# A change to a kernel

A Trainium2 kernel in Tile for eight cores. Each change is traced through the code before it is run; then its result is given, and at the end why.

## The reference

~~~python
import numpy as np
import jax
import jax.numpy as jnp
def _softmax(x, axis=-1):
    return jax.nn.softmax(x, axis=axis)
def _gelu(x):
    return jax.nn.gelu(x, approximate=True)
def _silu(x):
    return jax.nn.silu(x)
def _sigmoid(x):
    return jax.nn.sigmoid(x)
def _layernorm(x, axis=-1, eps=1e-05):
    m = jnp.mean(x, axis=axis, keepdims=True)
    v = jnp.var(x, axis=axis, keepdims=True)
    return (x - m) / jnp.sqrt(v + eps)
def _scatter_add(tgt, idx, src, axis=0):
    return tgt.at[idx].add(src)
def _segment_sum(src, seg, n):
    return jax.ops.segment_sum(src, seg, n)
kernel_name = 'mk_seq_postln_d1_jaxref_r4_0efc3c'
def setup_float32(seed: int=0):
    np.random.seed(seed)
    _w = jnp.asarray
    def _L0_attn_setup():
        import jax, jax.numpy as jnp
        import numpy as np
        key = jax.random.key(0)
        ks = jax.random.split(key, 6)
        B, T, D, N = (8, 1024, 256, 16)
        s = 0.02
        return {'x': jax.random.normal(ks[0], (B, T, D), jnp.float32), 'Wd': jax.random.normal(ks[1], (D, D), jnp.float32) * s, 'bd': jnp.zeros((D,), jnp.float32), 'Wb': jax.random.normal(ks[2], (D, N), jnp.float32) * s, 'bb': jnp.zeros((N,), jnp.float32), 'Wc': jax.random.normal(ks[3], (D, N), jnp.float32) * s, 'bc': jnp.zeros((N,), jnp.float32), 'Wo': jax.random.normal(ks[4], (D, D), jnp.float32) * s, 'bo': jnp.zeros((D,), jnp.float32), 'A': jax.random.normal(ks[5], (D, N), jnp.float32) * 0.01}
    _L0_attn_in = _L0_attn_setup()
    def _L0_ffn_setup():
        import jax, jax.numpy as jnp
        import numpy as np
        B, S, H, I, E = (2, 1024, 256, 128, 8)
        key = jax.random.key(0)
        ks = jax.random.split(key, 5)
        scale_h = 1.0 / np.sqrt(H)
        scale_i = 1.0 / np.sqrt(I)
        return {'hidden_states': jax.random.normal(ks[0], (B, S, H), dtype=jnp.float32), 'gate_w': jax.random.normal(ks[1], (E, H), dtype=jnp.float32) * scale_h, 'w_gate': jax.random.normal(ks[2], (E, I, H), dtype=jnp.float32) * scale_h, 'w_up': jax.random.normal(ks[3], (E, I, H), dtype=jnp.float32) * scale_h, 'w_down': jax.random.normal(ks[4], (E, H, I), dtype=jnp.float32) * scale_i}
    _L0_ffn_in = _L0_ffn_setup()
    _d = {'L0_attn_x': _L0_attn_in['x'], 'L0_attn_Wd': _L0_attn_in['Wd'], 'L0_attn_bd': _L0_attn_in['bd'], 'L0_attn_Wb': _L0_attn_in['Wb'], 'L0_attn_bb': _L0_attn_in['bb'], 'L0_attn_Wc': _L0_attn_in['Wc'], 'L0_attn_bc': _L0_attn_in['bc'], 'L0_attn_Wo': _L0_attn_in['Wo'], 'L0_attn_bo': _L0_attn_in['bo'], 'L0_attn_A': _L0_attn_in['A'], 'L0_ffn_gate_w': _L0_ffn_in['gate_w'], 'L0_ffn_w_gate': _L0_ffn_in['w_gate'], 'L0_ffn_w_up': _L0_ffn_in['w_up'], 'L0_ffn_w_down': _L0_ffn_in['w_down']}
    _x0 = _d['L0_attn_x']
    _d['L0_attn_x'] = jax.random.normal(jax.random.fold_in(jax.random.key(0), 1), (4, 1024, 256), dtype=_x0.dtype)
    del _x0
    return _d
def reference_float32(L0_attn_x, L0_attn_Wd, L0_attn_bd, L0_attn_Wb, L0_attn_bb, L0_attn_Wc, L0_attn_bc, L0_attn_Wo, L0_attn_bo, L0_attn_A, L0_ffn_gate_w, L0_ffn_w_gate, L0_ffn_w_up, L0_ffn_w_down):
    def _L0_attn_ref(x, Wd, bd, Wb, bb, Wc, bc, Wo, bo, A):
        import jax, jax.numpy as jnp
        import numpy as np
        delta = jax.nn.softplus(x @ Wd + bd)
        dbar = jnp.mean(delta, axis=-1, keepdims=True)
        Bt = x @ Wb + bb
        Ct = x @ Wc + bc
        sA = jax.nn.sigmoid(jnp.mean(A, axis=0))
        a = 1.0 - dbar
        b = dbar * Bt * sA
        def step(h, ab):
            at, bt = ab
            h = h * at + bt
            return (h, h)
        h0 = jnp.zeros((x.shape[0], A.shape[1]), x.dtype)
        _, hs = jax.lax.scan(step, h0, (jnp.swapaxes(a, 0, 1), jnp.swapaxes(b, 0, 1)))
        hs = jnp.swapaxes(hs, 0, 1)
        y = jnp.sum(hs * Ct, axis=-1, keepdims=True) * x
        return y @ Wo + bo
    def _L0_ffn_ref(hidden_states, gate_w, w_gate, w_up, w_down):
        import jax, jax.numpy as jnp
        import numpy as np
        B, S, H, I, E = (2, 1024, 256, 128, 8)
        b, s, h = hidden_states.shape
        x = hidden_states.reshape(-1, h)
        logits = x @ gate_w.T
        top_v = jnp.max(logits, axis=-1)
        sel = jnp.argmax(logits, axis=-1)
        rw = jax.nn.sigmoid(top_v)
        out = jnp.zeros_like(x)
        n_exp = gate_w.shape[0]
        for e in range(n_exp):
            mask = (sel == e).astype(x.dtype)
            xs = x * (rw * mask)[:, None]
            g = xs @ w_gate[e].T
            u = xs @ w_up[e].T
            out = out + u * jax.nn.silu(g) @ w_down[e].T
        return out.reshape(b, s, h)
    x = L0_attn_x
    x = _layernorm(x + _L0_attn_ref(x, L0_attn_Wd, L0_attn_bd, L0_attn_Wb, L0_attn_bb, L0_attn_Wc, L0_attn_bc, L0_attn_Wo, L0_attn_bo, L0_attn_A), axis=-1)
    x = _layernorm(x + _L0_ffn_ref(x, L0_ffn_gate_w, L0_ffn_w_gate, L0_ffn_w_up, L0_ffn_w_down), axis=-1)
    return x
_drawn_inputs = setup_float32
def setup_float32(seed=0):
    import zlib
    import numpy as np
    out = dict(_drawn_inputs(seed))
    spreads = {'L0_attn_bd': (0.0, 0.1),
     'L0_attn_bb': (0.0, 0.1),
     'L0_attn_bc': (0.0, 0.1),
     'L0_attn_bo': (0.0, 0.1)}
    factors = {}
    for name, (base, spread) in spreads.items():
        noise = np.random.default_rng([zlib.crc32(name.encode()), seed]).standard_normal(out[name].shape)
        drawn = base * np.exp(spread * noise) if base else spread * noise
        out[name] = jnp.asarray(drawn.astype(out[name].dtype))
    for name, factor in factors.items():
        out[name] = (out[name] * factor).astype(out[name].dtype)
    return out
def setup_inputs():
    return {k: jnp.asarray(v).astype(jnp.bfloat16) for k, v in setup_float32(0).items()}
def reference(**inputs):
    out = reference_float32(**{k: v.astype(jnp.float32) for k, v in inputs.items()})
    return jax.tree.map(lambda v: v.astype(jnp.bfloat16), out)
~~~

## The kernel

This version passes the check below.

~~~python
import math
from concourse import bass, mybir
from concourse.masks import make_identity
from concourse.libnrt import logical_to_physical_core_id, get_dma_mask_from_physical, PhysicalAddress
BF = mybir.dt.bfloat16
F32 = mybir.dt.float32
U32 = mybir.dt.uint32
ACT = mybir.ActivationFunctionType
OP = mybir.AluOpType
AX = mybir.AxisListType
ET = mybir.EngineType
T = 512
D = 256
N = 16
E = 8
I = 128
EPS = 1e-5
BIG = 1e30
def input_shard_spec():
    return {"L0_attn_x": (("core_a", "core_b"), None, None)}
def kernel(tc, ins, outs):
    nc = tc.nc
    out = outs[0]
    x = ins["L0_attn_x"]
    Wd, bd = ins["L0_attn_Wd"], ins["L0_attn_bd"]
    Wb, bb = ins["L0_attn_Wb"], ins["L0_attn_bb"]
    Wc, bc = ins["L0_attn_Wc"], ins["L0_attn_bc"]
    Wo, bo, A = ins["L0_attn_Wo"], ins["L0_attn_bo"], ins["L0_attn_A"]
    gw = ins["L0_ffn_gate_w"]
    w_gate, w_up, w_down = ins["L0_ffn_w_gate"], ins["L0_ffn_w_up"], ins["L0_ffn_w_down"]
    def mm(o, l, r, start=True, stop=True):
        nc.tensor.matmul(o, l, r, start=start, stop=stop)
    V, S, G = nc.vector, nc.scalar, nc.gpsimd
    row = lambda h: h[:].rearrange("(a d) -> a d", a=1)
    kp = lambda h: h[:, :].rearrange("(k p) d -> p k d", p=128)
    with tc.sbuf_pool(name="sb", bufs=1) as sb, tc.psum_pool(name="ps", bufs=1) as ps:
        def st(shape, dt, name):
            return sb.tile(shape, dt, name=name)
        bank = [ps.tile([128, 512], F32, name=f"bank{i}") for i in range(8)]
        xT = st([128, 2, 2 * T], BF, "xT")
        WoT = st([128, 2, D], BF, "WoT")
        x_tok = st([128, 4, D], BF, "x_tok")
        wgT = st([128, 2, E * I], BF, "wgT")
        wuT = st([128, 2, E * I], BF, "wuT")
        wdT = st([128, E * D], BF, "wdT")
        Wd_sb = st([128, 2, D], BF, "Wd_sb")
        Wo_sb = st([128, 2, D], BF, "Wo_sb")
        Wb_sb = st([128, 2, N], BF, "Wb_sb")
        A_sb = st([128, 2, N], BF, "A_sb")
        gw_sb = st([E, D], BF, "gw_sb")
        rbd = st([1, D], BF, "rbd")
        rbb = st([1, N], BF, "rbb")
        boB = st([128, D], BF, "boB")
        bcB = st([128, N], BF, "bcB")
        Wsm = st([128, 2, 32], BF, "Wsm")
        with tc.manual_schedule(engines={ET.PE, ET.DVE, ET.Activation, ET.Pool, ET.SP}):
            H = T // 2
            nc.sync.dma_start_transpose(out=xT[:, :, 0:T], in_=x[0][0:T])
            nc.scalar.dma_start(out=Wd_sb[:], in_=kp(Wd))
            nc.sync.dma_start_transpose(out=xT[:, :, T:2 * T], in_=x[0][T:2 * T])
            nc.scalar.dma_start(out=Wo_sb[:], in_=kp(Wo))
            nc.sync.dma_start_transpose(out=WoT[:], in_=Wo[:, :])
            pid = nc.sync.partition_id()
            nc.sync.dma_start(out=x_tok[:], in_=x[0][bass.ds((pid % 2) * T, T)].rearrange("(c p) d -> p c d", p=128))
            nc.sync.dma_start_transpose(out=wgT[:], in_=w_gate[:, :, :].rearrange("e i h -> (e i) h"))
            nc.sync.dma_start_transpose(out=wuT[:], in_=w_up[:, :, :].rearrange("e i h -> (e i) h"))
            nc.sync.dma_start_transpose(out=wdT[:].rearrange("p (o r) -> p o r", o=1), in_=w_down[:, :, :].rearrange("e h i -> (e h) i"))
            nc.gpsimd.dma_start(out=rbd[:], in_=row(bd))
            nc.gpsimd.dma_start(out=gw_sb[:], in_=gw[:, :])
            nc.gpsimd.dma_start(out=Wb_sb[:], in_=kp(Wb))
            nc.gpsimd.dma_start(out=rbb[:], in_=row(bb))
            identF = st([128, 128], F32, "identF")
            make_identity(nc, identF[:])
            nc.gpsimd.dma_start(out=A_sb[:], in_=kp(A))
            nc.gpsimd.dma_start(out=boB[:], in_=row(bo).to_broadcast([128, D]))
            nc.gpsimd.dma_start(out=Wsm[:, :, 0:N], in_=kp(Wc))
            nc.gpsimd.dma_start(out=bcB[:], in_=row(bc).to_broadcast([128, N]))
            warm = st([128, 256], F32, "warm")
            V.memset(warm[:], 0.0)
            tiny = st([128, 1], F32, "tiny")
            V.memset(tiny[:], 0.0)
            tiny2 = st([128, 2], F32, "tiny2")
            S.activation(tiny2[:, 0:1], tiny[:], ACT.Softplus)
            one = st([1, T], BF, "one")
            V.memset(one[:], 1.0)
            negD = st([128, N], BF, "negD")
            V.memset(negD[:], -1.0 / D)
            mhalf = st([128, 4], F32, "mhalf")
            V.memset(mhalf[:], -0.5)
            econ = st([N, 1], F32, "econ")
            V.memset(econ[:], math.e)
            warmb = warm[:].bitcast(BF)
            for i in range(6):
                mm(bank[7][:, :], warmb[:, 0:128], warmb[:, :])
            flagsrc = st([N, 2], F32, "flagsrc")
            V.memset(flagsrc[:, 0:1], 0.0)
            V.memset(flagsrc[:, 1:2], 1.0)
            iota8 = st([128, E], F32, "iota8")
            for e in range(E):
                V.memset(iota8[:, e:e + 1], float(e))
            vp = nc.vector.partition_id()
            flag = st([N, 1], F32, "flag")
            V.tensor_copy(flag[:], flagsrc[:, bass.ds(vp % 2, 1)])
            vown = (vp % 2) * T
            bB1, bB2 = bank[6], bank[7]
            pb, sm = bank[5], bank[1]
            bdT = st([128, 2], F32, "bdT")
            bbT = st([N, 1], F32, "bbT")
            for k in range(2):
                mm(bB1[:, k:k + 1], rbd[:, k * 128:(k + 1) * 128], one[:, 0:1])
            V.tensor_copy(bdT[:], bB1[:, 0:2])
            gsum = st([E, 1], F32, "gsum")
            gmean = st([E, 1], F32, "gmean")
            gwc = st([E, D], F32, "gwc")
            V.tensor_reduce(gsum[:], gw_sb[:], AX.X, OP.add)
            V.tensor_scalar(gmean[:], gsum[:], 1.0 / D, None, op0=OP.mult)
            ident = st([128, 128], BF, "ident")
            V.tensor_copy(ident[:], identF[:])
            V.tensor_scalar(gwc[:], gw_sb[:], gmean[:], None, op0=OP.subtract)
            sp0 = st([128, 2, T], BF, "sp0")
            sp1 = st([128, 2, T], BF, "sp1")
            def delta(banks, toks):
                for k in range(2):
                    for j in range(2):
                        mm(banks[k][:, :], Wd_sb[:, j, k * 128:(k + 1) * 128], xT[:, j, toks], j == 0, j == 1)
            def soft(bk, sp, k, sl):
                S.activation(sp[:, k, sl], bk[:, sl], ACT.Softplus, bias=bdT[:, k:k + 1], scale=1.0)
            def asum(dst, sp, off, n):
                mm(dst, one[:, 0:N], one[:, 0:n], True, False)
                for k in range(2):
                    mm(dst, negD[:, :], sp[:, k, off], False, k == 1)
            delta(bank[0:2], slice(0, T))
            for hh in range(2):
                for k in range(2):
                    soft(bank[k], sp0, k, slice(hh * H, hh * H + H))
            mm(bB2[0:N, 0:1], rbb[:, :], one[:, 0:1])
            V.tensor_scalar(bbT[:], bB2[0:N, 0:1], -1.0, None, op0=OP.mult)
            for j in range(2):
                mm(bB1[0:N, :], Wb_sb[:, j, :], xT[:, j, 0:T], j == 0, j == 1)
            nB = st([N, 2, T], F32, "nB")
            V.tensor_scalar(nB[:, 0, :], bB1[0:N, :], -1.0, bbT[:], op0=OP.mult, op1=OP.add)
            delta(bank[2:4], slice(T, 2 * T))
            for k in range(2):
                soft(bank[2 + k], sp1, k, slice(0, T))
            a0, a1, a2 = bank[4][0:N, 0:H], bank[0][0:N, 0:H], bank[4][0:N, :]
            asum(a0, sp0, slice(0, H), H)
            for k in range(2):
                nc.tensor.transpose(pb[:, 16 + k * 8:24 + k * 8], gwc[:, k * 128:(k + 1) * 128], identF[0:E, 0:E])
            for k in range(2):
                mm(pb[:, 48 + k:49 + k], boB[0:1, k * 128:(k + 1) * 128], one[:, 0:1])
            for k in range(2):
                mm(pb[0:N, 64:65], A_sb[:, k, :], negD[:, 0:1], k == 0, k == 1)
            for j in range(2):
                mm(bB2[0:N, :], Wb_sb[:, j, :], xT[:, j, T:2 * T], j == 0, j == 1)
            asum(a1, sp0, slice(H, T), H)
            S.activation(nB[:, 1, 0:128], bB2[0:N, 0:128], ACT.Identity, bias=bbT[:], scale=-1.0)
            S.activation(nB[:, 1, 128:T], bB2[0:N, 128:T], ACT.Identity, bias=bbT[:], scale=-1.0)
            S.activation(tiny2[:, 1:2], tiny[:], ACT.Silu)
            h1 = st([N, T], F32, "h1")
            h2 = st([N, T], F32, "h2")
            b1 = st([N, T], F32, "b1")
            b2 = st([N, T], F32, "b2")
            ownT = st([128, 2, T], BF, "ownT")
            If = st([N, 2, N], F32, "If")
            sA = st([N, 1], F32, "sA")
            nmA = st([N, 1], F32, "nmA")
            eA = st([N, 1], F32, "eA")
            eA1 = st([N, 1], F32, "eA1")
            Wlo = st([128, 2, 16], BF, "Wlo")
            boT = st([128, 2], BF, "boT")
            bog = st([128, E], F32, "bog")
            ghi = Wsm[:, :, 16:24]
            pg = pb[:, 16:32].rearrange("p (k e) -> p k e", k=2)
            pw = pb[:, 32:48].rearrange("p (k e) -> p k e", k=2)
            V.scalar_tensor_tensor(b1[:, 0:H], a0, -1.0, nB[:, 0, 0:H], op0=OP.add, op1=OP.mult)
            V.tensor_copy(ghi, pg)
            V.tensor_tensor_scan(h1[:, 0:H], a0, b1[:, 0:H], 0.0, OP.mult, OP.add)
            V.tensor_tensor(Wlo[:, :, 0:8], pg, ghi, op=OP.subtract)
            V.tensor_copy(boT[:], pb[:, 48:50])
            V.tensor_copy(nmA[:], pb[0:N, 64:65])
            V.scalar_tensor_tensor(b1[:, H:T], a1, -1.0, nB[:, 0, H:T], op0=OP.add, op1=OP.mult)
            V.tensor_copy(ownT[:], xT[:, :, bass.ds(vown, T)])
            V.tensor_tensor_scan(h1[:, H:T], a1, b1[:, H:T], h1[:, H - 1:H], OP.mult, OP.add)
            G.tensor_tensor(eA[:], econ[:], nmA[:], op=OP.pow)
            for d in range(2):
                n = 0
                for o in range(2):
                    for r in (Wsm[:, o, 16:24], Wlo[:, o, 0:8]):
                        mm(pb[:, 32 + d * 8:40 + d * 8], WoT[:, o, d * 128:(d + 1) * 128], r, n == 0, n == 3)
                        n += 1
            n = 0
            for k in range(2):
                for r in (Wsm[:, k, 16:24], Wlo[:, k, 0:8]):
                    mm(pb[:, 56:64], boT[:, k:k + 1].to_broadcast([128, 128]), r, n == 0, n == 3)
                    n += 1
            V.tensor_copy(Wsm[:, :, 24:32], pw)
            V.tensor_copy(bog[:], pb[:, 56:64])
            V.tensor_tensor(Wlo[:, :, 8:16], pw, Wsm[:, :, 24:32], op=OP.subtract)
            V.tensor_scalar(eA1[:], eA[:], 1.0, None, op0=OP.add)
            V.reciprocal(sA[:], eA1[:])
            asum(a2, sp1, slice(0, T), T)
            zv = lambda c: bank[2 + c // 2][:, (c % 2) * 256:(c % 2 + 1) * 256]
            def zmm(c):
                for j in range(2):
                    mm(zv(c), ownT[:, j, c * 128:(c + 1) * 128], Wo_sb[:, j, :], j == 0, j == 1)
            zmm(0)
            zmm(1)
            for c in range(4):
                for j in range(2):
                    l = ownT[:, j, c * 128:(c + 1) * 128]
                    mm(sm[:, c * 32:(c + 1) * 32], l, Wsm[:, j, :], j == 0, False)
                    mm(sm[:, c * 32 + 16:c * 32 + 32], l, Wlo[:, j, :], False, j == 1)
            zmm(2)
            zmm(3)
            def scan2(t0, t1, mid=()):
                tk = slice(t0, t1)
                V.scalar_tensor_tensor(b2[:, tk], a2[:, tk], -1.0, nB[:, 1, tk], op0=OP.add, op1=OP.mult)
                for f in mid:
                    f()
                init = h1[:, T - 1:T] if t0 == 0 else h2[:, t0 - 1:t0]
                V.tensor_tensor_scan(h2[:, tk], a2[:, tk], b2[:, tk], init, OP.mult, OP.add)
            def mk_if():
                V.tensor_scalar(If[:, 1, :], identF[0:N, 0:N], flag[:], sA[:], op0=OP.mult, op1=OP.mult)
            scan2(0, 128, [mk_if])
            V.scalar_tensor_tensor(If[:, 0, :], identF[0:N, 0:N], sA[:], If[:, 1, :], op0=OP.mult, op1=OP.subtract)
            sms = st([128, 4, 32], F32, "sms")
            V.tensor_copy(sms[:], sm[:, 0:128].rearrange("p (c f) -> p c f", c=4))
            Cb = st([128, 4, N], F32, "Cb")
            lx = st([128, 4, E], F32, "lx")
            def bcast(ap, n):
                return ap.unsqueeze(1).to_broadcast([128, 4, n])
            V.tensor_tensor(Cb[:], sms[:, :, 0:N], bcast(bcB[:], N), op=OP.add)
            xb = st([128, 4, D], F32, "xb")
            for c in range(4):
                G.tensor_tensor(xb[:, c, :], x_tok[:, c, :], boB[:], op=OP.add)
            hps = sm[:, 128:192]
            s = st([128, 4], F32, "s")
            v = st([128, 4, D], BF, "v")
            mv = st([128, 4, 2], F32, "mv")
            rh = st([128, 4], F32, "rh")
            rstd = st([128, 4], F32, "rstd")
            xsT = st([128, 4, 2, 128], BF, "xsT")
            mine = st([128, 4, D], BF, "mine")
            recv = st([128, 8, 4, D], BF, "recv")
            lg = st([128, 4, E], F32, "lg")
            mx = st([128, 4, 8], F32, "mx")
            ix = st([128, 4, 8], U32, "ix")
            ixf = st([128, 4], F32, "ixf")
            nb = st([128, 4, E], BF, "nb")
            th = st([128, 4], F32, "th")
            r = st([128, 4], F32, "r")
            xs = st([128, 4, D], BF, "xs")
            bn = st([128, 4, 6], F32, "bn")
            vr = st([128, 4], F32, "vr")
            jk = st([128, N], F32, "jk")
            zs = st([128, 4, D], F32, "zs")
            def ch_hps(c):
                mm(hps[:, c * N:(c + 1) * N], h1[:, c * 128:(c + 1) * 128], If[:, 0, :], True, False)
                mm(hps[:, c * N:(c + 1) * N], h2[:, c * 128:(c + 1) * 128], If[:, 1, :], False, True)
            def ch_s(c):
                V.tensor_tensor_reduce(jk[:], hps[:, c * N:(c + 1) * N], Cb[:, c, :], 1.0, 0.0, OP.mult, OP.add, s[:, c:c + 1])
            def ch_v_dve(c):
                V.scalar_tensor_tensor(v[:, c, :], zv(c), s[:, c:c + 1], xb[:, c, :], op0=OP.mult, op1=OP.add)
            def ch_v_act(c):
                S.activation(zs[:, c, :], zv(c), ACT.Identity, scale=s[:, c:c + 1])
                G.tensor_tensor(v[:, c, :], zs[:, c, :], xb[:, c, :], op=OP.add)
            def ch_bn(c):
                V.bn_stats(bn[:, c, :], v[:, c, :])
            def ch_ag(c):
                V.bn_aggr(mv[:, c, :], bn[:, c, :])
            def ch_vr(c):
                V.tensor_scalar(vr[:, c:c + 1], mv[:, c, 1:2], 4.0, 4.0 * EPS, op0=OP.mult, op1=OP.add)
            def ch_pow(c0, n):
                G.tensor_tensor(rh[:, c0:c0 + n], vr[:, c0:c0 + n], mhalf[:, 0:n], op=OP.pow)
            def ch_lg(c):
                V.scalar_tensor_tensor(lg[:, c, :], sms[:, c, 24:32], s[:, c:c + 1], lx[:, c, :], op0=OP.mult, op1=OP.add)
            def ch_mx(c):
                V.max(mx[:, c, :], lg[:, c, :])
            def ch_ix(c):
                V.max_index(ix[:, c, :], mx[:, c, :], lg[:, c, :])
            def ch_ixf(c):
                V.tensor_copy(ixf[:, c:c + 1], ix[:, c, 0:1])
            def ch_nb(c):
                V.tensor_scalar(nb[:, c, :], iota8[:], ixf[:, c:c + 1], -BIG, op0=OP.not_equal, op1=OP.mult)
            def ch_tanh(c):
                S.activation(th[:, c:c + 1], mx[:, c, 0:1], ACT.Tanh, scale=rh[:, c:c + 1])
            def ch_r(c):
                V.scalar_tensor_tensor(r[:, c:c + 1], th[:, c:c + 1], 1.0, rh[:, c:c + 1], op0=OP.add, op1=OP.mult)
            def ch_xs(c):
                V.tensor_scalar(xs[:, c, :], v[:, c, :], mv[:, c, 0:1], r[:, c:c + 1], op0=OP.subtract, op1=OP.mult)
            def ch_T(c):
                for k in range(2):
                    mm(sm[:, 256 + k * 128:384 + k * 128], xs[:, c, k * 128:(k + 1) * 128], ident[:])
                S.activation(xsT[:, c, :, :], sm[:, 256:512].rearrange("p (k t) -> p k t", k=2), ACT.Identity)
            gu_banks = [(bank[4], bank[6]), (bank[5], bank[7])]
            acc_bank = [bank[0], bank[2], bank[0], bank[2]]
            hs = {}
            def gu(k):
                c, g = k // 2, k % 2
                ub, gb = gu_banks[(k + 1) % 2]
                for e in range(4):
                    ee = 4 * g + e
                    oo = gb[:, e * 128:(e + 1) * 128]
                    for j in range(2):
                        mm(oo, wgT[:, j, ee * 128:(ee + 1) * 128], xsT[:, c, j, :], j == 0, False)
                    mm(oo, nb[:, c, ee:ee + 1].to_broadcast([128, 128]), ident[:], False, True)
                for e in range(4):
                    ee = 4 * g + e
                    for j in range(2):
                        mm(ub[:, e * 128:(e + 1) * 128], wuT[:, j, ee * 128:(ee + 1) * 128], xsT[:, c, j, :], j == 0, j == 1)
                sg = st([128, 512], BF, f"sg{k}")
                S.activation(sg[:], gb[:, :], ACT.Silu)
                hs[k] = (st([128, 512], BF, f"h{k}"), sg, ub)
            def hmul(k):
                h, sg, ub = hs[k]
                V.tensor_tensor(h[:], ub[:, :], sg[:], op=OP.mult)
            def down(k):
                c, g = k // 2, k % 2
                for e in range(4):
                    ee = 4 * g + e
                    mm(acc_bank[c][:, 0:256], hs[k][0][:, e * 128:(e + 1) * 128], wdT[:, ee * 256:(ee + 1) * 256], ee == 0, ee == 7)
            o = st([128, 4, D], F32, "o")
            bnf = st([128, 4, 6], F32, "bnf")
            m2 = st([128, 4, 2], F32, "m2")
            vrf = st([128, 4], F32, "vrf")
            r2 = st([128, 4], F32, "r2")
            nm2 = st([128, 4], F32, "nm2")
            def ln_a(c):
                V.scalar_tensor_tensor(o[:, c, :], v[:, c, :], rstd[:, c:c + 1], acc_bank[c][:, 0:256], op0=OP.mult, op1=OP.add)
                V.bn_stats(bnf[:, c, :], o[:, c, :])
                V.bn_aggr(m2[:, c, :], bnf[:, c, :])
                V.tensor_scalar(vrf[:, c:c + 1], m2[:, c, 1:2], EPS, None, op0=OP.add)
                G.tensor_tensor(r2[:, c:c + 1], vrf[:, c:c + 1], mhalf[:, 0:1], op=OP.pow)
            def ln_b(c, on_act):
                if on_act:
                    V.scalar_tensor_tensor(nm2[:, c:c + 1], m2[:, c, 0:1], -1.0, r2[:, c:c + 1], op0=OP.mult, op1=OP.mult)
                    S.activation(mine[:, c, :], o[:, c, :], ACT.Identity, bias=nm2[:, c:c + 1], scale=r2[:, c:c + 1])
                else:
                    V.tensor_scalar(mine[:, c, :], o[:, c, :], m2[:, c, 0:1], r2[:, c:c + 1], op0=OP.subtract, op1=OP.mult)
            def ms(r0, r1):
                G.memset(recv[:, r0:r1].rearrange("p a b c -> p (a b c)").bitcast(F32), 0.0)
            ch_hps(0); ch_s(0)
            V.tensor_tensor(lx[:], sms[:, :, 16:24], bcast(bog[:], E), op=OP.add)
            ch_v_dve(0); ch_lg(0); ch_bn(0); ch_mx(0); ch_ag(0); ch_ix(0); ch_vr(0); ch_pow(0, 1)
            scan2(128, 256, [lambda: ch_ixf(0)]); ch_nb(0); ch_hps(1); ch_tanh(0)
            ch_s(1)
            ch_r(0); ch_xs(0); ch_T(0)
            ch_v_dve(1); ch_lg(1); ch_bn(1); ch_mx(1); ch_ag(1); ch_ix(1); ch_vr(1); ch_pow(1, 1)
            ch_ixf(1); ch_tanh(1)
            gu(0)
            scan2(256, 512, [lambda: ch_nb(1)]); ch_hps(2); ch_hps(3)
            ch_r(1); ch_xs(1); hmul(0); ch_T(1)
            ch_s(2); ch_s(3); ch_v_act(2); ch_v_act(3)
            gu(1)
            ch_lg(2); ch_lg(3); ch_mx(2); ch_mx(3); ch_ix(2); ch_ix(3)
            V.tensor_copy(ixf[:, 2:4], ix[:, 2:4, 0])
            ch_nb(2); ch_nb(3)
            hmul(1); down(0)
            ch_bn(2); ch_bn(3); ch_ag(2); ch_ag(3)
            V.tensor_scalar(vr[:, 2:4], mv[:, 2:4, 1], 4.0, 4.0 * EPS, op0=OP.mult, op1=OP.add)
            ch_pow(2, 2); ch_tanh(2); ch_tanh(3)
            gu(2)
            V.tensor_scalar(rstd[:, 0:2], rh[:, 0:2], 2.0, None, op0=OP.mult)
            down(1)
            hmul(2)
            ch_r(2); ch_r(3); ch_xs(2); ch_xs(3); ch_T(2)
            V.tensor_scalar(rstd[:, 2:4], rh[:, 2:4], 2.0, None, op0=OP.mult)
            ms(1, 4); ms(4, 8)
        of = out[:, :, :].rearrange("a b c -> (a b) c").rearrange("(r c p) d -> p r c d", r=8, p=128)
        with tc.collective(replica_groups=[list(range(8))], shared_outs=[recv[:]], sems=4) as cc:
            def send(w, c0, c1):
                sem = cc.sems[w]
                for arm in tc.SwitchCoreId([ET.Pool], n=512):
                    rk = arm.logical % 8
                    base = arm.logical - rk
                    tp = logical_to_physical_core_id(base, arm.node_id_4)
                    tpa = PhysicalAddress.from_phys(tp, node_id=arm.node_id_4)
                    if rk != 0:
                        m = get_dma_mask_from_physical(arm.pa.phys, tp)
                        cc.remote_dma(recv[:, rk, c0:c1, :], mine[:, c0:c1, :], remote_sem=sem, pid=tpa.pnc, routing_id=tpa.rid, dma_engine_mask=m)
                    else:
                        cc.wait_entry_barrier(synchronizes=[recv[:, :, c0:c1, :]])
                        tot = sum(get_dma_mask_from_physical(logical_to_physical_core_id(base + k, arm.node_id_4), tp).bit_count() for k in range(1, 8))
                        cc.wait_inc(sem, tot, acquire=[recv[:, 1:8, c0:c1, :]])
                nc.sync.dma_start(out=of[:, 0, c0:c1, :], in_=mine[:, c0:c1, :])
                nc.sync.dma_start(out=of[:, 1:8, c0:c1, :], in_=recv[:, 1:8, c0:c1, :])
            with tc.manual_schedule(engines={ET.PE, ET.DVE, ET.Activation, ET.Pool, ET.SP}):
                gu(3); ch_T(3); down(2); ln_a(0); hmul(3)
                gu(4); down(3); ln_b(0, True); send(0, 0, 1); ln_a(1); hmul(4)
                gu(5); down(4); ln_b(1, True); send(1, 1, 2); hmul(5)
                gu(6); down(5); ln_a(2); hmul(6)
                gu(7); down(6); ln_b(2, True); send(2, 2, 3); hmul(7)
                down(7)
                ln_a(3); ln_b(3, False); send(3, 3, 4)
~~~

## The check

Each version is built for the chip and then run in the instruction-level simulator with its race detector on. The run must end, and the outputs must be finite and agree with the reference within bounds. A version can fail by a data race, a semaphore race, a deadlock, NaN or inf, wrong values, a read of memory that it has not written, or a refusal by the build. The simulator fills memory that was never written with NaN and refuses most reads of bytes that still belong to an earlier tile. Tile gives a tile its slot at its first write; tiles of one tag take their slots in the order in which the code first writes them, while other ready work may be reordered; a deadlock over slots is found when the kernel is built.

## Change 1, to the kernel above

~~~diff
--- before.py
+++ after.py
@@ -16,6 +16,7 @@
 I = 128
 EPS = 1e-5
 BIG = 1e30
+L = 48
 def input_shard_spec():
     return {"L0_attn_x": (("core_a", "core_b"), None, None)}
 def kernel(tc, ins, outs):
@@ -45,15 +46,18 @@
         wdT = st([128, E * D], BF, "wdT")
         Wd_sb = st([128, 2, D], BF, "Wd_sb")
         Wo_sb = st([128, 2, D], BF, "Wo_sb")
-        Wb_sb = st([128, 2, N], BF, "Wb_sb")
-        A_sb = st([128, 2, N], BF, "A_sb")
+        AW = st([128, 2, 2, L], BF, "AW")
         gw_sb = st([E, D], BF, "gw_sb")
         rbd = st([1, D], BF, "rbd")
-        rbb = st([1, N], BF, "rbb")
+        rbb = st([1, L], BF, "rbb")
         boB = st([128, D], BF, "boB")
         bcB = st([128, N], BF, "bcB")
         Wsm = st([128, 2, 32], BF, "Wsm")
         with tc.manual_schedule(engines={ET.PE, ET.DVE, ET.Activation, ET.Pool, ET.SP}):
+            warm = st([128, 256], F32, "warm")
+            V.memset(warm[:], 0.0)
+            V.memset(rbb[:], 0.0)
+            V.memset(AW[:], 0.0)
             H = T // 2
             nc.sync.dma_start_transpose(out=xT[:, :, 0:T], in_=x[0][0:T])
             nc.scalar.dma_start(out=Wd_sb[:], in_=kp(Wd))
@@ -67,121 +71,128 @@
             nc.sync.dma_start_transpose(out=wdT[:].rearrange("p (o r) -> p o r", o=1), in_=w_down[:, :, :].rearrange("e h i -> (e h) i"))
             nc.gpsimd.dma_start(out=rbd[:], in_=row(bd))
             nc.gpsimd.dma_start(out=gw_sb[:], in_=gw[:, :])
-            nc.gpsimd.dma_start(out=Wb_sb[:], in_=kp(Wb))
-            nc.gpsimd.dma_start(out=rbb[:], in_=row(bb))
+            nc.gpsimd.dma_start(out=AW[:, :, 1, 0:N], in_=kp(Wb))
+            nc.gpsimd.dma_start(out=rbb[:, 0:N], in_=row(bb))
             identF = st([128, 128], F32, "identF")
             make_identity(nc, identF[:])
-            nc.gpsimd.dma_start(out=A_sb[:], in_=kp(A))
+            nc.gpsimd.dma_start(out=AW[:, :, 0, 0:N], in_=kp(A))
             nc.gpsimd.dma_start(out=boB[:], in_=row(bo).to_broadcast([128, D]))
             nc.gpsimd.dma_start(out=Wsm[:, :, 0:N], in_=kp(Wc))
             nc.gpsimd.dma_start(out=bcB[:], in_=row(bc).to_broadcast([128, N]))
-            warm = st([128, 256], F32, "warm")
-            V.memset(warm[:], 0.0)
             tiny = st([128, 1], F32, "tiny")
             V.memset(tiny[:], 0.0)
             tiny2 = st([128, 2], F32, "tiny2")
             S.activation(tiny2[:, 0:1], tiny[:], ACT.Softplus)
             one = st([1, T], BF, "one")
             V.memset(one[:], 1.0)
-            negD = st([128, N], BF, "negD")
+            negD = st([128, L], BF, "negD")
             V.memset(negD[:], -1.0 / D)
+            V.memset(negD[:, N:32], 0.0)
             mhalf = st([128, 4], F32, "mhalf")
             V.memset(mhalf[:], -0.5)
-            econ = st([N, 1], F32, "econ")
+            econ = st([L, 1], F32, "econ")
             V.memset(econ[:], math.e)
             warmb = warm[:].bitcast(BF)
-            for i in range(6):
-                mm(bank[7][:, :], warmb[:, 0:128], warmb[:, :])
-            flagsrc = st([N, 2], F32, "flagsrc")
-            V.memset(flagsrc[:, 0:1], 0.0)
-            V.memset(flagsrc[:, 1:2], 1.0)
+            def dummy(n, b):
+                for _ in range(n):
+                    mm(bank[b][:, :], warmb[:, 0:128], warmb[:, :])
+            dummy(6, 7)
+            flagsrc = st([L, 2], F32, "flagsrc")
+            V.memset(flagsrc[:], 0.0)
+            V.memset(flagsrc[0:N, 0:1], 1.0)
+            V.memset(flagsrc[32:L, 1:2], 1.0)
             iota8 = st([128, E], F32, "iota8")
             for e in range(E):
                 V.memset(iota8[:, e:e + 1], float(e))
             vp = nc.vector.partition_id()
-            flag = st([N, 1], F32, "flag")
-            V.tensor_copy(flag[:], flagsrc[:, bass.ds(vp % 2, 1)])
+            fl = st([L, 1], F32, "fl")
+            V.tensor_copy(fl[:], flagsrc[:, bass.ds(vp % 2, 1)])
             vown = (vp % 2) * T
-            bB1, bB2 = bank[6], bank[7]
             pb, sm = bank[5], bank[1]
             bdT = st([128, 2], F32, "bdT")
-            bbT = st([N, 1], F32, "bbT")
             for k in range(2):
-                mm(bB1[:, k:k + 1], rbd[:, k * 128:(k + 1) * 128], one[:, 0:1])
-            V.tensor_copy(bdT[:], bB1[:, 0:2])
+                mm(bank[6][:, k:k + 1], rbd[:, k * 128:(k + 1) * 128], one[:, 0:1])
+            V.tensor_copy(bdT[:], bank[6][:, 0:2])
             gsum = st([E, 1], F32, "gsum")
             gmean = st([E, 1], F32, "gmean")
             gwc = st([E, D], F32, "gwc")
             V.tensor_reduce(gsum[:], gw_sb[:], AX.X, OP.add)
-            V.tensor_scalar(gmean[:], gsum[:], 1.0 / D, None, op0=OP.mult)
             ident = st([128, 128], BF, "ident")
             V.tensor_copy(ident[:], identF[:])
+            V.tensor_scalar(gmean[:], gsum[:], 1.0 / D, None, op0=OP.mult)
+            I48 = st([L, N], F32, "I48")
+            V.memset(I48[:], 0.0)
             V.tensor_scalar(gwc[:], gw_sb[:], gmean[:], None, op0=OP.subtract)
+            V.tensor_copy(rbb[:, 32:L], rbb[:, 0:N])
+            V.tensor_copy(AW[:, :, 1, 32:L], AW[:, :, 1, 0:N])
+            V.tensor_copy(I48[0:N, :], identF[0:N, 0:N])
+            V.tensor_copy(I48[32:L, :], identF[32:L, 32:L])
             sp0 = st([128, 2, T], BF, "sp0")
             sp1 = st([128, 2, T], BF, "sp1")
-            def delta(banks, toks):
-                for k in range(2):
-                    for j in range(2):
-                        mm(banks[k][:, :], Wd_sb[:, j, k * 128:(k + 1) * 128], xT[:, j, toks], j == 0, j == 1)
-            def soft(bk, sp, k, sl):
-                S.activation(sp[:, k, sl], bk[:, sl], ACT.Softplus, bias=bdT[:, k:k + 1], scale=1.0)
+            nB = st([L, 2, T], F32, "nB")
+            X = st([L, T], F32, "X")
+            b1 = st([L, T], F32, "b1")
+            b2 = st([L, T], F32, "b2")
+            def delta(dst, k, toks):
+                for j in range(2):
+                    mm(dst, Wd_sb[:, j, k * 128:(k + 1) * 128], xT[:, j, toks], j == 0, j == 1)
+            def soft(src, sp, k, sl):
+                S.activation(sp[:, k, sl], src, ACT.Softplus, bias=bdT[:, k:k + 1], scale=1.0)
             def asum(dst, sp, off, n):
-                mm(dst, one[:, 0:N], one[:, 0:n], True, False)
+                mm(dst, one[:, 0:L], one[:, 0:n], True, False)
                 for k in range(2):
                     mm(dst, negD[:, :], sp[:, k, off], False, k == 1)
-            delta(bank[0:2], slice(0, T))
+            def bsum(dst, toks, n):
+                for j in range(2):
+                    mm(dst, AW[:, j, 1, :], xT[:, j, toks], j == 0, False)
+                mm(dst, rbb[:, :], one[:, 0:n], False, True)
+            ha, hb = slice(0, H), slice(H, T)
             for hh in range(2):
                 for k in range(2):
-                    soft(bank[k], sp0, k, slice(hh * H, hh * H + H))
-            mm(bB2[0:N, 0:1], rbb[:, :], one[:, 0:1])
-            V.tensor_scalar(bbT[:], bB2[0:N, 0:1], -1.0, None, op0=OP.mult)
-            for j in range(2):
-                mm(bB1[0:N, :], Wb_sb[:, j, :], xT[:, j, 0:T], j == 0, j == 1)
-            nB = st([N, 2, T], F32, "nB")
-            V.tensor_scalar(nB[:, 0, :], bB1[0:N, :], -1.0, bbT[:], op0=OP.mult, op1=OP.add)
-            delta(bank[2:4], slice(T, 2 * T))
-            for k in range(2):
-                soft(bank[2 + k], sp1, k, slice(0, T))
-            a0, a1, a2 = bank[4][0:N, 0:H], bank[0][0:N, 0:H], bank[4][0:N, :]
-            asum(a0, sp0, slice(0, H), H)
+                    bk = bank[2 * hh + k][:, 0:H]
+                    delta(bk, k, slice(hh * H, hh * H + H))
+                    soft(bk, sp0, k, slice(hh * H, hh * H + H))
             for k in range(2):
                 nc.tensor.transpose(pb[:, 16 + k * 8:24 + k * 8], gwc[:, k * 128:(k + 1) * 128], identF[0:E, 0:E])
-            for k in range(2):
-                mm(pb[:, 48 + k:49 + k], boB[0:1, k * 128:(k + 1) * 128], one[:, 0:1])
-            for k in range(2):
-                mm(pb[0:N, 64:65], A_sb[:, k, :], negD[:, 0:1], k == 0, k == 1)
-            for j in range(2):
-                mm(bB2[0:N, :], Wb_sb[:, j, :], xT[:, j, T:2 * T], j == 0, j == 1)
-            asum(a1, sp0, slice(H, T), H)
-            S.activation(nB[:, 1, 0:128], bB2[0:N, 0:128], ACT.Identity, bias=bbT[:], scale=-1.0)
-            S.activation(nB[:, 1, 128:T], bB2[0:N, 128:T], ACT.Identity, bias=bbT[:], scale=-1.0)
-            S.activation(tiny2[:, 1:2], tiny[:], ACT.Silu)
-            h1 = st([N, T], F32, "h1")
-            h2 = st([N, T], F32, "h2")
-            b1 = st([N, T], F32, "b1")
-            b2 = st([N, T], F32, "b2")
             ownT = st([128, 2, T], BF, "ownT")
-            If = st([N, 2, N], F32, "If")
-            sA = st([N, 1], F32, "sA")
-            nmA = st([N, 1], F32, "nmA")
-            eA = st([N, 1], F32, "eA")
-            eA1 = st([N, 1], F32, "eA1")
             Wlo = st([128, 2, 16], BF, "Wlo")
             boT = st([128, 2], BF, "boT")
             bog = st([128, E], F32, "bog")
             ghi = Wsm[:, :, 16:24]
             pg = pb[:, 16:32].rearrange("p (k e) -> p k e", k=2)
             pw = pb[:, 32:48].rearrange("p (k e) -> p k e", k=2)
-            V.scalar_tensor_tensor(b1[:, 0:H], a0, -1.0, nB[:, 0, 0:H], op0=OP.add, op1=OP.mult)
+            Ifs = st([L, N], F32, "Ifs")
+            sA = st([L, 1], F32, "sA")
+            nmA = st([L, 1], F32, "nmA")
+            eA = st([L, 1], F32, "eA")
+            eA1 = st([L, 1], F32, "eA1")
+            V.tensor_copy(ownT[:], xT[:, :, bass.ds(vown, T)])
             V.tensor_copy(ghi, pg)
-            V.tensor_tensor_scan(h1[:, 0:H], a0, b1[:, 0:H], 0.0, OP.mult, OP.add)
             V.tensor_tensor(Wlo[:, :, 0:8], pg, ghi, op=OP.subtract)
+            V.tensor_copy(AW[:, :, 0, 32:L], AW[:, :, 0, 0:N])
+            bsum(bank[6][0:L, ha], ha, H)
+            a0, a1, a2 = bank[4][0:L, 0:H], bank[2][0:L, 0:H], bank[0][0:L, :]
+            asum(a0, sp0, ha, H)
+            V.tensor_scalar(nB[:, 0, ha], bank[6][0:L, ha], -1.0, None, op0=OP.mult)
+            V.scalar_tensor_tensor(b1[:, ha], a0, -1.0, nB[:, 0, ha], op0=OP.add, op1=OP.mult)
+            delta(bank[0][:, :], 0, slice(T, 2 * T))
+            soft(bank[0][:, :], sp1, 0, slice(0, T))
+            for k in range(2):
+                mm(pb[:, 48 + k:49 + k], boB[0:1, k * 128:(k + 1) * 128], one[:, 0:1])
+            for k in range(2):
+                mm(pb[0:L, 64:65], AW[:, k, 0, :], negD[:, 0:1], k == 0, k == 1)
             V.tensor_copy(boT[:], pb[:, 48:50])
-            V.tensor_copy(nmA[:], pb[0:N, 64:65])
-            V.scalar_tensor_tensor(b1[:, H:T], a1, -1.0, nB[:, 0, H:T], op0=OP.add, op1=OP.mult)
-            V.tensor_copy(ownT[:], xT[:, :, bass.ds(vown, T)])
-            V.tensor_tensor_scan(h1[:, H:T], a1, b1[:, H:T], h1[:, H - 1:H], OP.mult, OP.add)
-            G.tensor_tensor(eA[:], econ[:], nmA[:], op=OP.pow)
+            V.tensor_copy(nmA[:], pb[0:L, 64:65])
+            V.tensor_tensor_scan(X[:, ha], a0, b1[:, ha], 0.0, OP.mult, OP.add)
+            bsum(bank[6][0:L, hb], hb, H)
+            V.tensor_scalar(nB[:, 0, hb], bank[6][0:L, hb], -1.0, None, op0=OP.mult)
+            delta(bank[1][:, :], 1, slice(T, 2 * T))
+            soft(bank[1][:, :], sp1, 1, slice(0, T))
+            asum(a1, sp0, hb, H)
+            bsum(bank[7][0:L, :], slice(T, 2 * T), T)
+            S.activation(nB[32:L, 1, 0:128], bank[7][32:L, 0:128], ACT.Identity, scale=-1.0)
+            S.activation(nB[32:L, 1, 128:T], bank[7][32:L, 128:T], ACT.Identity, scale=-1.0)
+            S.activation(tiny2[:, 1:2], tiny[:], ACT.Silu)
             for d in range(2):
                 n = 0
                 for o in range(2):
@@ -193,13 +204,14 @@
                 for r in (Wsm[:, k, 16:24], Wlo[:, k, 0:8]):
                     mm(pb[:, 56:64], boT[:, k:k + 1].to_broadcast([128, 128]), r, n == 0, n == 3)
                     n += 1
+            V.scalar_tensor_tensor(b1[:, hb], a1, -1.0, nB[:, 0, hb], op0=OP.add, op1=OP.mult)
             V.tensor_copy(Wsm[:, :, 24:32], pw)
+            V.tensor_tensor_scan(X[:, hb], a1, b1[:, hb], X[:, H - 1:H], OP.mult, OP.add)
+            V.tensor_tensor(Wlo[:, :, 8:16], pw, Wsm[:, :, 24:32], op=OP.subtract)
             V.tensor_copy(bog[:], pb[:, 56:64])
-            V.tensor_tensor(Wlo[:, :, 8:16], pw, Wsm[:, :, 24:32], op=OP.subtract)
-            V.tensor_scalar(eA1[:], eA[:], 1.0, None, op0=OP.add)
-            V.reciprocal(sA[:], eA1[:])
+            G.tensor_tensor(eA[:], econ[:], nmA[:], op=OP.pow)
             asum(a2, sp1, slice(0, T), T)
-            zv = lambda c: bank[2 + c // 2][:, (c % 2) * 256:(c % 2 + 1) * 256]
+            zv = lambda c: bank[3 - c // 2][:, (c % 2) * 256:(c % 2 + 1) * 256]
             def zmm(c):
                 for j in range(2):
                     mm(zv(c), ownT[:, j, c * 128:(c + 1) * 128], Wo_sb[:, j, :], j == 0, j == 1)
@@ -212,24 +224,26 @@
                     mm(sm[:, c * 32 + 16:c * 32 + 32], l, Wlo[:, j, :], False, j == 1)
             zmm(2)
             zmm(3)
-            def scan2(t0, t1, mid=()):
+            def b_own(t0, t1):
                 tk = slice(t0, t1)
-                V.scalar_tensor_tensor(b2[:, tk], a2[:, tk], -1.0, nB[:, 1, tk], op0=OP.add, op1=OP.mult)
-                for f in mid:
-                    f()
-                init = h1[:, T - 1:T] if t0 == 0 else h2[:, t0 - 1:t0]
-                V.tensor_tensor_scan(h2[:, tk], a2[:, tk], b2[:, tk], init, OP.mult, OP.add)
-            def mk_if():
-                V.tensor_scalar(If[:, 1, :], identF[0:N, 0:N], flag[:], sA[:], op0=OP.mult, op1=OP.mult)
-            scan2(0, 128, [mk_if])
-            V.scalar_tensor_tensor(If[:, 0, :], identF[0:N, 0:N], sA[:], If[:, 1, :], op0=OP.mult, op1=OP.subtract)
+                V.scalar_tensor_tensor(b2[32:L, tk], a2[32:L, tk], -1.0, nB[32:L, 1, tk], op0=OP.add, op1=OP.mult)
+            def s_own(t0, t1):
+                tk = slice(t0, t1)
+                init = X[32:L, T - 1:T] if t0 == 0 else X[32:L, t0 - 1:t0]
+                V.tensor_tensor_scan(X[32:L, tk], a2[32:L, tk], b2[32:L, tk], init, OP.mult, OP.add)
             sms = st([128, 4, 32], F32, "sms")
-            V.tensor_copy(sms[:], sm[:, 0:128].rearrange("p (c f) -> p c f", c=4))
             Cb = st([128, 4, N], F32, "Cb")
             lx = st([128, 4, E], F32, "lx")
             def bcast(ap, n):
                 return ap.unsqueeze(1).to_broadcast([128, 4, n])
+            b_own(0, 128)
+            V.tensor_scalar(eA1[:], eA[:], 1.0, None, op0=OP.add)
+            s_own(0, 128)
+            V.reciprocal(sA[:], eA1[:])
+            V.tensor_copy(sms[:], sm[:, 0:128].rearrange("p (c f) -> p c f", c=4))
+            V.tensor_scalar(Ifs[:], I48[:], fl[:], sA[:], op0=OP.mult, op1=OP.mult)
             V.tensor_tensor(Cb[:], sms[:, :, 0:N], bcast(bcB[:], N), op=OP.add)
+            V.tensor_tensor(lx[:], sms[:, :, 16:24], bcast(bog[:], E), op=OP.add)
             xb = st([128, 4, D], F32, "xb")
             for c in range(4):
                 G.tensor_tensor(xb[:, c, :], x_tok[:, c, :], boB[:], op=OP.add)
@@ -255,8 +269,7 @@
             jk = st([128, N], F32, "jk")
             zs = st([128, 4, D], F32, "zs")
             def ch_hps(c):
-                mm(hps[:, c * N:(c + 1) * N], h1[:, c * 128:(c + 1) * 128], If[:, 0, :], True, False)
-                mm(hps[:, c * N:(c + 1) * N], h2[:, c * 128:(c + 1) * 128], If[:, 1, :], False, True)
+                mm(hps[:, c * N:(c + 1) * N], X[:, c * 128:(c + 1) * 128], Ifs[:, :])
             def ch_s(c):
                 V.tensor_tensor_reduce(jk[:], hps[:, c * N:(c + 1) * N], Cb[:, c, :], 1.0, 0.0, OP.mult, OP.add, s[:, c:c + 1])
             def ch_v_dve(c):
@@ -293,7 +306,7 @@
                     mm(sm[:, 256 + k * 128:384 + k * 128], xs[:, c, k * 128:(k + 1) * 128], ident[:])
                 S.activation(xsT[:, c, :, :], sm[:, 256:512].rearrange("p (k t) -> p k t", k=2), ACT.Identity)
             gu_banks = [(bank[4], bank[6]), (bank[5], bank[7])]
-            acc_bank = [bank[0], bank[2], bank[0], bank[2]]
+            acc_bank = [bank[0], bank[3], bank[0], bank[3]]
             hs = {}
             def gu(k):
                 c, g = k // 2, k % 2
@@ -339,30 +352,32 @@
                     V.tensor_scalar(mine[:, c, :], o[:, c, :], m2[:, c, 0:1], r2[:, c:c + 1], op0=OP.subtract, op1=OP.mult)
             def ms(r0, r1):
                 G.memset(recv[:, r0:r1].rearrange("p a b c -> p (a b c)").bitcast(F32), 0.0)
-            ch_hps(0); ch_s(0)
-            V.tensor_tensor(lx[:], sms[:, :, 16:24], bcast(bog[:], E), op=OP.add)
+            ch_hps(0); dummy(6, 7); ch_s(0)
             ch_v_dve(0); ch_lg(0); ch_bn(0); ch_mx(0); ch_ag(0); ch_ix(0); ch_vr(0); ch_pow(0, 1)
-            scan2(128, 256, [lambda: ch_ixf(0)]); ch_nb(0); ch_hps(1); ch_tanh(0)
+            b_own(128, 256); ch_ixf(0); s_own(128, 256); ch_nb(0); ch_hps(1); ch_tanh(0)
+            ch_r(0); ch_xs(0); ch_T(0)
+            gu(0)
             ch_s(1)
-            ch_r(0); ch_xs(0); ch_T(0)
             ch_v_dve(1); ch_lg(1); ch_bn(1); ch_mx(1); ch_ag(1); ch_ix(1); ch_vr(1); ch_pow(1, 1)
-            ch_ixf(1); ch_tanh(1)
-            gu(0)
-            scan2(256, 512, [lambda: ch_nb(1)]); ch_hps(2); ch_hps(3)
-            ch_r(1); ch_xs(1); hmul(0); ch_T(1)
+            ch_ixf(1); ch_tanh(1); ch_nb(1)
+            gu(1)
+            hmul(0); ch_r(1); ch_xs(1); ch_T(1)
+            b_own(256, 512); s_own(256, 512)
+            hmul(1); down(0)
+            gu(2)
+            down(1)
+            ch_hps(2); ch_hps(3)
+            gu(3)
             ch_s(2); ch_s(3); ch_v_act(2); ch_v_act(3)
-            gu(1)
             ch_lg(2); ch_lg(3); ch_mx(2); ch_mx(3); ch_ix(2); ch_ix(3)
             V.tensor_copy(ixf[:, 2:4], ix[:, 2:4, 0])
+            hmul(2); down(2)
             ch_nb(2); ch_nb(3)
-            hmul(1); down(0)
             ch_bn(2); ch_bn(3); ch_ag(2); ch_ag(3)
             V.tensor_scalar(vr[:, 2:4], mv[:, 2:4, 1], 4.0, 4.0 * EPS, op0=OP.mult, op1=OP.add)
             ch_pow(2, 2); ch_tanh(2); ch_tanh(3)
-            gu(2)
             V.tensor_scalar(rstd[:, 0:2], rh[:, 0:2], 2.0, None, op0=OP.mult)
-            down(1)
-            hmul(2)
+            hmul(3)
             ch_r(2); ch_r(3); ch_xs(2); ch_xs(3); ch_T(2)
             V.tensor_scalar(rstd[:, 2:4], rh[:, 2:4], 2.0, None, op0=OP.mult)
             ms(1, 4); ms(4, 8)
@@ -385,10 +400,9 @@
                 nc.sync.dma_start(out=of[:, 0, c0:c1, :], in_=mine[:, c0:c1, :])
                 nc.sync.dma_start(out=of[:, 1:8, c0:c1, :], in_=recv[:, 1:8, c0:c1, :])
             with tc.manual_schedule(engines={ET.PE, ET.DVE, ET.Activation, ET.Pool, ET.SP}):
-                gu(3); ch_T(3); down(2); ln_a(0); hmul(3)
-                gu(4); down(3); ln_b(0, True); send(0, 0, 1); ln_a(1); hmul(4)
-                gu(5); down(4); ln_b(1, True); send(1, 1, 2); hmul(5)
-                gu(6); down(5); ln_a(2); hmul(6)
-                gu(7); down(6); ln_b(2, True); send(2, 2, 3); hmul(7)
+                gu(4); ln_a(0); ch_T(3); down(3); hmul(4)
+                gu(5); down(4); ln_b(0, True); send(0, 0, 1); ln_a(1); hmul(5)
+                gu(6); down(5); ln_b(1, True); send(1, 1, 2); hmul(6)
+                gu(7); down(6); ln_a(2); hmul(7); ln_b(2, True); send(2, 2, 3)
                 down(7)
                 ln_a(3); ln_b(3, False); send(3, 3, 4)
~~~

### Trace

1. The diff in order, without judgement.
- `L = 48` added.
- `Wb_sb`, `A_sb` become `AW [128,2,2,48]`; `rbb` widens to `[1,48]`.
- `warm` moves ahead of the DMAs and zero memsets of `rbb`, `AW` are added there; the DMAs' destinations become `AW[:, :, 1, 0:N]`, `rbb[:, 0:N]`, `AW[:, :, 0, 0:N]`.
- `negD`, `econ`, `flagsrc`, `fl`, `nB`, `b1`, `b2` get 48 partitions or columns; `dummy(n, b)` is new.
- Partitions or columns 32:48 of `rbb`, `AW`, `I48` are filled by copies.
- `delta`, `soft`, `asum`, `bsum` are regrouped over banks 0 to 4, 6, 7. `a0` is in bank 4, `a1` in bank 2, `a2` in bank 0.
- `h1`, `h2` become one `X [48,512]`; `scan2` becomes `b_own` and `s_own`; `If` becomes `Ifs`.
- `zv` uses banks 3 and 2; `acc_bank` is 0, 3, 0, 3.
- The chunk schedule is reordered, and `gu(3)`, `down(2)`, `hmul(3)` move before the collective.

2. Removed names. `bB1`, `bB2`, `bbT`, `flag`, `h1`, `h2`, `If`, `Wb_sb`, `A_sb`, `scan2`, `mk_if`: every former reader is on a minus line. `ch_hps` now names `X` and `Ifs`, and `H`, `ha`, `hb` are set before use. No stale name remains.

3. First writers of the padded data. `V.memset(AW[:], 0.0)` and `V.memset(rbb[:], 0.0)` precede the DMAs, which overwrite columns 0:16. The copies fill 32:48 from 0:16 after those DMAs in the code, and `bsum` and the `pb[0:L, 64:65]` matmuls come after the copies. Columns 16:32 stay zero. `negD` is -1/256 with 16:32 set to 0. `flagsrc` is zeroed whole before its two partial memsets. `I48` is zeroed whole, then rows 0:16 and 32:48 get identity blocks. `X` gets all 48 rows from `X[:, ha]` and `X[:, hb]`. `nB[:, 1]` and `b2` are written only on rows 32:48; are rows 0:32 read? `b_own` and `s_own` slice `32:L` everywhere, so no.

4. What do the gap rows 16:32 produce? `asum` gives 1 + 0 = 1, so `a0 - 1` is 0; `bsum` gives 0. Hence b = 0, and the scan from 0.0 stays 0. `nmA` is 0 there, `eA` is e^0 = 1 and `sA` 0.5, while `I48` is 0. Everything is finite and contributes nothing.

5. Signs. `bsum` is x·Wb + bb, and `nB` is its negative. The product (a - 1)·(-B) equals dbar·B, as the reference has it before `sA`. On the second half `S.activation(nB[32:L, 1, ...], scale=-1.0)` now needs no bias, because the rbb matmul has already added it.

6. In-place scan. Rows 32:48 first hold a duplicate of the first-half state. `s_own(0, 128)` takes `X[32:L, T-1:T]`, the state at token 511, and overwrites columns 0:127. Could column 511 be lost before it is used? Only `s_own(256, 512)` writes it, which starts from column 255. `s_own(128, 256)` starts from column 127, already second-half state. The chain is right.

7. Readout. For an even core `fl` is 1 on rows 0:16, which `s_own` never touches, so `X.T @ Ifs` gives first-half states. For an odd core it is 1 on rows 32:48. `ch_hps(0)` follows `s_own(0, 128)`, `ch_hps(1)` follows `s_own(128, 256)`, and `ch_hps(2)`, `ch_hps(3)` follow `s_own(256, 512)`. The token ranges match. `Ifs` carries `sA`, and `V.reciprocal(sA[:], eA1[:])` precedes it.

8. Operand legality. Partition 32 starts with 16 partitions: memset, copy, activation, scan and scalar_tensor_tensor all start their inputs and outputs in quadrant 1. In `s_own`, `a2` is the one PSUM tensor; `b2` and the initial `X` column both start at partition 32 in SBUF. The Trainium skill's VectorE page warns of two SBUF inputs in different quadrants; none appears. Its PSUM page allows one PSUM tensor input to a VectorE instruction: `a0` with `nB`, and `a2` with `b2`, keep to that. The Pool pow reads `econ` and `nmA`, both SBUF. Matmul K = 48 and M = 48 start at partition 0; N is at most 512.

9. Banks before the chunks. First-half delta: (hh,k) = (0,0) bank 0, (0,1) bank 1, (1,0) bank 2, (1,1) bank 3, each `[:, 0:H]`, read by `soft`. Second-half delta reuses banks 0 and 1 after those softplus calls. `a1` enters bank 2 after `soft` of (1,0), and `a2` enters bank 0 after `soft(bank[0])` made `sp1`. Bank 6 has bdT, then `bsum` on `ha`, then on `hb`, each read by the vector engine. Does the start flag of `hb` harm `ha`? By the Trainium skill's PSUM page it clears bits, not data, and the `ha` group has already ended. Tile orders the cross-engine bank accesses.

10. `zv`. Chunks 0 and 1 go to bank 3. Chunks 2 and 3 go to bank 2, after the `X[:, hb]` scan, which precedes `zmm(2)` in the code. Does that vector scan wait on something behind `zmm(2)` on PE? It follows the `pw` copy, whose matmuls come before `asum(a2)`. No cycle.

11. Accumulation in bank 0. `a2` is last read by `s_own(256, 512)`, and `down(0)` is written after it, so its start overwrites dead data. Between `down(0)` and `down(1)` only `gu(2)` runs on PE, in banks 5 and 7. `down(2)` starts bank 3 after `ch_v_dve(1)` read zv(1); `ch_T(2)`, `gu(4)` and `ch_T(3)` before `down(3)` use banks 1, 5 and 7. `ln_a(0)` reads bank 0 before `down(4)`; `ln_a(1)` reads bank 3 before `down(6)`. `ln_a(2)` follows `down(5)`, and `ln_a(3)` follows `down(7)`. No partial sum is cleared.

12. Gate and up banks. Even k uses (5,7), odd k (4,6). `gu(2)` needs `hmul(0)`, `gu(3)` needs `hmul(1)`, `gu(4)` needs `hmul(2)`, `gu(5)` needs `hmul(3)`, `gu(6)` needs `hmul(4)`, `gu(7)` needs `hmul(5)`: each hmul stands earlier. `dummy(6, 7)` hits bank 7 after both activations that read it and before `gu(0)` restarts it. Bank 4's `a0` and bank 5's `bog` are consumed well before.

13. Chunk inputs. `gu(0)` and `gu(1)` have `ch_T(0)`, `ch_nb(0)`. `gu(2)` and `gu(3)` have `ch_T(1)`, `ch_nb(1)`. `gu(4)` has `ch_T(2)` and `ch_nb(2)`; `gu(6)` follows `ch_T(3)`. `lx` is formed after `sms` and `bog`. `rstd[:, 0:2]` is set before `ln_a(0)`, and `rstd[:, 2:4]` before `ln_a(2)`.

14. Collective. `send` is unedited, with semaphores 0 to 3 used once each, and each `send` follows its `ln_b`. Does core 0 block others by waiting in `send(2)` before the Pool pow of `ln_a(3)`? The other cores' sends need no later work from core 0. `ms` still precedes the collective.

15. Space. `h1` and `h2` give way to one `X`, saving 2 KiB; `AW` adds 256 bytes. No pressure appears.

16. Weighing. No fault was found. The riskiest new access is the in-place scan on `X[32:L]`, closed by `X[32:L, T - 1:T] if t0 == 0 else X[32:L, t0 - 1:t0]` together with column 511 being overwritten last. Next is `down(0)` over `a2`, closed by `s_own(256, 512)` standing before it. The forecast is a pass, with residual risk in builder checks on 48-row operands.

Verdict before the run: it passes the check (chance of passing: 86 in 100).

### Result

The version passed the check.

## Why change 1 passed

A near version gave wrong values:

~~~text
AssertionError: relative error 1.013005e-01 > 2e-2
assert 0.10130045812497354 < 0.02
~~~

From that version to this one (the hunks that bear on the fault; 2 others are left out):

~~~diff
--- before.py
+++ after.py
@@ -55,4 +55,8 @@
         Wsm = st([128, 2, 32], BF, "Wsm")
         with tc.manual_schedule(engines={ET.PE, ET.DVE, ET.Activation, ET.Pool, ET.SP}):
+            warm = st([128, 256], F32, "warm")
+            V.memset(warm[:], 0.0)
+            V.memset(rbb[:], 0.0)
+            V.memset(AW[:], 0.0)
             H = T // 2
             nc.sync.dma_start_transpose(out=xT[:, :, 0:T], in_=x[0][0:T])
@@ -76,12 +80,8 @@
             nc.gpsimd.dma_start(out=Wsm[:, :, 0:N], in_=kp(Wc))
             nc.gpsimd.dma_start(out=bcB[:], in_=row(bc).to_broadcast([128, N]))
-            warm = st([128, 256], F32, "warm")
-            V.memset(warm[:], 0.0)
             tiny = st([128, 1], F32, "tiny")
             V.memset(tiny[:], 0.0)
             tiny2 = st([128, 2], F32, "tiny2")
             S.activation(tiny2[:, 0:1], tiny[:], ACT.Softplus)
-            V.memset(AW[:], 0.0)
-            V.memset(rbb[:], 0.0)
             one = st([1, T], BF, "one")
             V.memset(one[:], 1.0)
@@ -155,28 +155,5 @@
             for k in range(2):
                 nc.tensor.transpose(pb[:, 16 + k * 8:24 + k * 8], gwc[:, k * 128:(k + 1) * 128], identF[0:E, 0:E])
-            bsum(bank[6][0:L, ha], ha, H)
             ownT = st([128, 2, T], BF, "ownT")
-            V.tensor_copy(ownT[:], xT[:, :, bass.ds(vown, T)])
-            a0, a1, a2 = bank[4][0:L, 0:H], bank[2][0:L, 0:H], bank[4][0:L, :]
-            asum(a0, sp0, ha, H)
-            delta(bank[0][:, :], 0, slice(T, 2 * T))
-            soft(bank[0][:, :], sp1, 0, slice(0, T))
-            bsum(bank[6][0:L, hb], hb, H)
-            for k in range(2):
-                mm(pb[:, 48 + k:49 + k], boB[0:1, k * 128:(k + 1) * 128], one[:, 0:1])
-            delta(bank[1][:, :], 1, slice(T, 2 * T))
-            soft(bank[1][:, :], sp1, 1, slice(0, T))
-            asum(a1, sp0, hb, H)
-            bsum(bank[7][0:L, :], slice(T, 2 * T), T)
-            for k in range(2):
-                mm(pb[0:L, 64:65], AW[:, k, 0, :], negD[:, 0:1], k == 0, k == 1)
-            S.activation(nB[32:L, 1, 0:128], bank[7][32:L, 0:128], ACT.Identity, scale=-1.0)
-            S.activation(nB[32:L, 1, 128:T], bank[7][32:L, 128:T], ACT.Identity, scale=-1.0)
-            S.activation(tiny2[:, 1:2], tiny[:], ACT.Silu)
-            Ifs = st([L, N], F32, "Ifs")
-            sA = st([L, 1], F32, "sA")
-            nmA = st([L, 1], F32, "nmA")
-            eA = st([L, 1], F32, "eA")
-            eA1 = st([L, 1], F32, "eA1")
             Wlo = st([128, 2, 16], BF, "Wlo")
             boT = st([128, 2], BF, "boT")
@@ -185,12 +162,36 @@
             pg = pb[:, 16:32].rearrange("p (k e) -> p k e", k=2)
             pw = pb[:, 32:48].rearrange("p (k e) -> p k e", k=2)
+            Ifs = st([L, N], F32, "Ifs")
+            sA = st([L, 1], F32, "sA")
+            nmA = st([L, 1], F32, "nmA")
+            eA = st([L, 1], F32, "eA")
+            eA1 = st([L, 1], F32, "eA1")
+            V.tensor_copy(ownT[:], xT[:, :, bass.ds(vown, T)])
             V.tensor_copy(ghi, pg)
+            V.tensor_tensor(Wlo[:, :, 0:8], pg, ghi, op=OP.subtract)
+            V.tensor_copy(AW[:, :, 0, 32:L], AW[:, :, 0, 0:N])
+            bsum(bank[6][0:L, ha], ha, H)
+            a0, a1, a2 = bank[4][0:L, 0:H], bank[2][0:L, 0:H], bank[0][0:L, :]
+            asum(a0, sp0, ha, H)
             V.tensor_scalar(nB[:, 0, ha], bank[6][0:L, ha], -1.0, None, op0=OP.mult)
-            V.tensor_tensor(Wlo[:, :, 0:8], pg, ghi, op=OP.subtract)
             V.scalar_tensor_tensor(b1[:, ha], a0, -1.0, nB[:, 0, ha], op0=OP.add, op1=OP.mult)
-            V.tensor_copy(AW[:, :, 0, 32:L], AW[:, :, 0, 0:N])
+            delta(bank[0][:, :], 0, slice(T, 2 * T))
+            soft(bank[0][:, :], sp1, 0, slice(0, T))
+            for k in range(2):
+                mm(pb[:, 48 + k:49 + k], boB[0:1, k * 128:(k + 1) * 128], one[:, 0:1])
+            for k in range(2):
+                mm(pb[0:L, 64:65], AW[:, k, 0, :], negD[:, 0:1], k == 0, k == 1)
+            V.tensor_copy(boT[:], pb[:, 48:50])
+            V.tensor_copy(nmA[:], pb[0:L, 64:65])
             V.tensor_tensor_scan(X[:, ha], a0, b1[:, ha], 0.0, OP.mult, OP.add)
-            V.tensor_copy(boT[:], pb[:, 48:50])
+            bsum(bank[6][0:L, hb], hb, H)
             V.tensor_scalar(nB[:, 0, hb], bank[6][0:L, hb], -1.0, None, op0=OP.mult)
+            delta(bank[1][:, :], 1, slice(T, 2 * T))
+            soft(bank[1][:, :], sp1, 1, slice(0, T))
+            asum(a1, sp0, hb, H)
+            bsum(bank[7][0:L, :], slice(T, 2 * T), T)
+            S.activation(nB[32:L, 1, 0:128], bank[7][32:L, 0:128], ACT.Identity, scale=-1.0)
+            S.activation(nB[32:L, 1, 128:T], bank[7][32:L, 128:T], ACT.Identity, scale=-1.0)
+            S.activation(tiny2[:, 1:2], tiny[:], ACT.Silu)
             for d in range(2):
                 n = 0
@@ -362,8 +362,9 @@
             ch_ixf(1); ch_tanh(1); ch_nb(1)
             gu(1)
-            hmul(0); ch_r(1); ch_xs(1); ch_T(1); down(0)
+            hmul(0); ch_r(1); ch_xs(1); ch_T(1)
+            b_own(256, 512); s_own(256, 512)
+            hmul(1); down(0)
             gu(2)
-            b_own(256, 512); s_own(256, 512)
-            hmul(1); down(1)
+            down(1)
             ch_hps(2); ch_hps(3)
             gu(3)
~~~

The easiest place to break is the padding. `AW` and `rbb` need zeros in columns 16:32 and loaded weights in 0:16, so the whole-tile memsets must come first. Here `V.memset(rbb[:], 0.0)` and `V.memset(AW[:], 0.0)` stand before `nc.gpsimd.dma_start(out=AW[:, :, 1, 0:N], in_=kp(Wb))` and the other two loads.

The near version had them after the loads and before the 32:48 copies. Wb, bb and A were erased, so `bsum` gave 0, `nB` and `X` were 0, and the attention reduced to its bias `bo`. That is finite and race-free, matching `relative error 1.013005e-01 > 2e-2`. The deciding rule is Tile's: it keeps overlapping writes in program order, so the last one stands.

The near version held a second fault: `a2` in `bank[4][0:L, :]`, while `gu(1)` writes its up products into bank 4 before `b_own(256, 512)`. With `nB` zero and the initial state zero, the scan gives zero for any finite `a2`, so that run cannot show it. In the passing version `a2` is in `bank[0][0:L, :]` and `s_own(256, 512)` stands before `down(0)`. What the second fault alone would give is not run.

On a chip. No chip run of this version is shown, and a pass in the simulator leaves that open.

The trace in hindsight. The forecast was right. Step 3 decided it: the zero memsets "precede the DMAs, which overwrite columns 0:16". Step 11 closed the other risk, `a2` in bank 0 read out before `down(0)`. Recounting holds: `AW` takes 384 bytes per partition against 128 for the two old tiles, so 256 more, and one `[.., 512]` fp32 tile saves 2 KiB. The result settles step 16's doubt about builder checks on 48-row operands and bears out step 10's "No cycle". Step 14's question presumes that core 0 waits in `send`; by default `cc.wait_inc` executes nothing and holds no engine, and core 0's later accesses to the buffers in `acquire=` wait for the count, so the step's answer stands.

To carry over. When separate tiles are merged into a zero-padded one, check that the whole-tile memset precedes every partial load in program order. When a late read of a PSUM value is moved down the schedule, check which later matmul reuses its bank.
